# Re-spreading the expert-weight splitting over the cross-attention steps and the FFN chunks

A Trainium2 kernel in raw Bass, reviewed for correctness before it was run.

## The reference

~~~python
import numpy as np
import jax
import jax.numpy as jnp
def _softmax(x, axis=-1):
    return jax.nn.softmax(x, axis=axis)
def _gelu(x):
    return jax.nn.gelu(x, approximate=True)
def _silu(x):
    return jax.nn.silu(x)
def _sigmoid(x):
    return jax.nn.sigmoid(x)
def _layernorm(x, axis=-1, eps=1e-05):
    m = jnp.mean(x, axis=axis, keepdims=True)
    v = jnp.var(x, axis=axis, keepdims=True)
    return (x - m) / jnp.sqrt(v + eps)
def _scatter_add(tgt, idx, src, axis=0):
    return tgt.at[idx].add(src)
def _segment_sum(src, seg, n):
    return jax.ops.segment_sum(src, seg, n)
kernel_name = 'mk_xattn_ffn_d1_seqx_r4_17b2b6'
def setup_inputs(seed: int=0):
    np.random.seed(seed)
    _w = jnp.asarray
    def _rec_inputs():
        import jax
        import jax.numpy as jnp
        _rk = jax.random.key(seed)
        x = 7.22e-05 + 1 * jax.random.normal(jax.random.fold_in(_rk, 1), (1, 2048, 256), jnp.float32)
        _lenS = 2048 - jax.random.randint(jax.random.fold_in(_rk, 7), (1,), 0, max(1, 2048 // 4) + 1, jnp.int32)
        _lenS2 = 1601 - jax.random.randint(jax.random.fold_in(_rk, 8), (1,), 0, max(1, 1601 // 4) + 1, jnp.int32)
        _ctx_1024P = jax.random.normal(jax.random.fold_in(_rk, 11), (1, 16, 256), jnp.float32)
        _ctx_1024c = jax.random.dirichlet(jax.random.fold_in(_rk, 511), 0.3 * jnp.ones((16,), jnp.float32), (1, 1601))
        _ctx_1024t = jnp.einsum('bsk,bkd->bsd', _ctx_1024c, _ctx_1024P)
        _ctx_1024t = _ctx_1024t * jax.lax.rsqrt(jnp.mean(jnp.square(_ctx_1024t)) + 1e-12) * 0.953939
        ctx_1024 = 4.13588e-05 + 0.999923 * (_ctx_1024t + 0.3 * jax.random.normal(jax.random.fold_in(_rk, 611), (1, 1601, 256), jnp.float32))
        return (x, ctx_1024)
    x, ctx_1024 = _rec_inputs()
    def _L0_xattn_setup():
        import jax, jax.numpy as jnp
        import numpy as np
        B, S, D, DFF = (4, 512, 256, 1024)
        EPS = 1e-05
        def layernorm(x, gamma, beta):
            mu = jnp.mean(x, axis=-1, keepdims=True)
            var = jnp.var(x, axis=-1, keepdims=True)
            return (x - mu) * jax.lax.rsqrt(var + EPS) * gamma + beta
        def attention(Q, K, V, causal):
            d_k = Q.shape[-1]
            scores = jnp.einsum('bqd,bkd->bqk', Q, K) / jnp.sqrt(jnp.asarray(d_k, Q.dtype))
            if causal:
                q_len, k_len = (scores.shape[-2], scores.shape[-1])
                mask = jnp.tril(jnp.ones((q_len, k_len), dtype=bool))
                scores = jnp.where(mask[None], scores, jnp.asarray(-jnp.inf, scores.dtype))
            w = jax.nn.softmax(scores, axis=-1)
            return jnp.einsum('bqk,bkd->bqd', w, V)
        key = jax.random.key(seed)
        ks = jax.random.split(key, 12)
        sd = 0.02
        return {'y': jax.random.normal(ks[0], (B, S, D), jnp.float32), 'Z': jax.random.normal(ks[1], (B, S, D), jnp.float32), 'w1': jax.random.normal(ks[2], (D, DFF), jnp.float32) * sd, 'b1': jnp.zeros((DFF,), jnp.float32), 'w2': jax.random.normal(ks[3], (DFF, D), jnp.float32) * sd, 'b2': jnp.zeros((D,), jnp.float32), 'g1': jnp.ones((D,), jnp.float32), 'beta1': jnp.zeros((D,), jnp.float32), 'g2': jnp.ones((D,), jnp.float32), 'beta2': jnp.zeros((D,), jnp.float32), 'g3': jnp.ones((D,), jnp.float32), 'beta3': jnp.zeros((D,), jnp.float32)}
    _L0_xattn_all = _L0_xattn_setup()
    _L0_xattn_in = {k: v for k, v in _L0_xattn_all.items() if k in ('w1', 'b1', 'w2', 'b2', 'g1', 'beta1', 'g2', 'beta2', 'g3', 'beta3')}
    del _L0_xattn_all
    def _L0_ffn_setup():
        import jax, jax.numpy as jnp
        import numpy as np
        TOP_K = 2
        key = jax.random.key(seed)
        k0, k1, k2, k3, k4 = jax.random.split(key, 5)
        B, S, H, I, E = (1, 1024, 256, 512, 8)
        hidden_states = jax.random.normal(k0, (B, S, H), dtype=jnp.float32)
        wg = jax.random.normal(k1, (E, H), dtype=jnp.float32) * 0.02
        w1 = jax.random.normal(k2, (E, I, H), dtype=jnp.float32) * 0.02
        w3 = jax.random.normal(k3, (E, I, H), dtype=jnp.float32) * 0.02
        w2 = jax.random.normal(k4, (E, H, I), dtype=jnp.float32) * 0.02
        return {'hidden_states': hidden_states, 'wg': wg, 'w1': w1, 'w3': w3, 'w2': w2}
    _L0_ffn_all = _L0_ffn_setup()
    _L0_ffn_in = {k: v for k, v in _L0_ffn_all.items() if k in ('wg', 'w1', 'w3', 'w2')}
    del _L0_ffn_all
    return {'x': x, 'ctx_1024': ctx_1024, 'L0_xattn_w1': _L0_xattn_in['w1'], 'L0_xattn_b1': _L0_xattn_in['b1'], 'L0_xattn_w2': _L0_xattn_in['w2'], 'L0_xattn_b2': _L0_xattn_in['b2'], 'L0_xattn_g1': _L0_xattn_in['g1'], 'L0_xattn_beta1': _L0_xattn_in['beta1'], 'L0_xattn_g2': _L0_xattn_in['g2'], 'L0_xattn_beta2': _L0_xattn_in['beta2'], 'L0_xattn_g3': _L0_xattn_in['g3'], 'L0_xattn_beta3': _L0_xattn_in['beta3'], 'L0_ffn_wg': _L0_ffn_in['wg'], 'L0_ffn_w1': _L0_ffn_in['w1'], 'L0_ffn_w3': _L0_ffn_in['w3'], 'L0_ffn_w2': _L0_ffn_in['w2']}
def reference(x, ctx_1024, L0_xattn_w1, L0_xattn_b1, L0_xattn_w2, L0_xattn_b2, L0_xattn_g1, L0_xattn_beta1, L0_xattn_g2, L0_xattn_beta2, L0_xattn_g3, L0_xattn_beta3, L0_ffn_wg, L0_ffn_w1, L0_ffn_w3, L0_ffn_w2):
    import jax
    import jax.numpy as jnp
    def _L0_xattn_ref(y, Z, w1, b1, w2, b2, g1, beta1, g2, beta2, g3, beta3):
        import jax, jax.numpy as jnp
        import numpy as np
        B, S, D, DFF = (4, 512, 256, 1024)
        EPS = 1e-05
        def layernorm(x, gamma, beta):
            mu = jnp.mean(x, axis=-1, keepdims=True)
            var = jnp.var(x, axis=-1, keepdims=True)
            return (x - mu) * jax.lax.rsqrt(var + EPS) * gamma + beta
        def attention(Q, K, V, causal):
            d_k = Q.shape[-1]
            scores = jnp.einsum('bqd,bkd->bqk', Q, K) / jnp.sqrt(jnp.asarray(d_k, Q.dtype))
            if causal:
                q_len, k_len = (scores.shape[-2], scores.shape[-1])
                mask = jnp.tril(jnp.ones((q_len, k_len), dtype=bool))
                scores = jnp.where(mask[None], scores, jnp.asarray(-jnp.inf, scores.dtype))
            w = jax.nn.softmax(scores, axis=-1)
            return jnp.einsum('bqk,bkd->bqd', w, V)
        sa = attention(y, y, y, causal=True)
        y = layernorm(y + sa, g1, beta1)
        ca = attention(y, Z, Z, causal=False)
        y = layernorm(y + ca, g2, beta2)
        h = jax.nn.relu(jnp.einsum('bsd,df->bsf', y, w1) + b1)
        ff = jnp.einsum('bsf,fd->bsd', h, w2) + b2
        y = layernorm(y + ff, g3, beta3)
        return y
    def _L0_ffn_ref(hidden_states, wg, w1, w3, w2):
        import jax, jax.numpy as jnp
        import numpy as np
        TOP_K = 2
        orig_shape = hidden_states.shape
        H = orig_shape[-1]
        E = wg.shape[0]
        x = hidden_states.reshape(-1, H)
        router_logits = x @ wg.T
        probs = jax.nn.softmax(router_logits, axis=-1)
        topk_w, topk_idx = jax.lax.top_k(probs, TOP_K)
        topk_w = topk_w / jnp.sum(topk_w, axis=-1, keepdims=True)
        expert_w = jnp.sum(jax.nn.one_hot(topk_idx, E, dtype=x.dtype) * topk_w[..., None], axis=1)
        h1 = jnp.einsum('th,eih->tei', x, w1)
        h3 = jnp.einsum('th,eih->tei', x, w3)
        y = jnp.einsum('tei,ehi->teh', jax.nn.silu(h1) * h3, w2)
        out = jnp.einsum('te,teh->th', expert_w, y)
        return out.reshape(orig_shape)
    x = x + _L0_xattn_ref(_layernorm(x, axis=-1), ctx_1024, L0_xattn_w1, L0_xattn_b1, L0_xattn_w2, L0_xattn_b2, L0_xattn_g1, L0_xattn_beta1, L0_xattn_g2, L0_xattn_beta2, L0_xattn_g3, L0_xattn_beta3)
    x = x + _L0_ffn_ref(_layernorm(x, axis=-1), L0_ffn_wg, L0_ffn_w1, L0_ffn_w3, L0_ffn_w2)
    return x
_drawn_inputs = setup_inputs
def setup_inputs(seed=0):
    import zlib
    import numpy as np
    out = dict(_drawn_inputs(seed))
    spreads = {'L0_xattn_b1': (0.0, 0.362),
     'L0_xattn_b2': (0.0, 0.1),
     'L0_xattn_g1': (1.0, 0.2),
     'L0_xattn_beta1': (0.0, 0.1),
     'L0_xattn_g2': (1.0, 0.2),
     'L0_xattn_beta2': (0.0, 0.1),
     'L0_xattn_g3': (1.0, 0.2),
     'L0_xattn_beta3': (0.0, 0.1)}
    factors = {'L0_ffn_wg': 7.48, 'L0_ffn_w1': 6.58, 'L0_ffn_w3': 6.507, 'L0_ffn_w2': 6.51}
    for name, (base, spread) in spreads.items():
        noise = np.random.default_rng([zlib.crc32(name.encode()), seed]).standard_normal(out[name].shape)
        drawn = base * np.exp(spread * noise) if base else spread * noise
        out[name] = jnp.asarray(drawn.astype(out[name].dtype))
    for name, factor in factors.items():
        out[name] = (out[name] * factor).astype(out[name].dtype)
    return out
~~~

## The kernel before

This version passed the check below.

Parts that the change does not touch are left out, as marked.

~~~python
import numpy as np
import concourse.bass as bass
from concourse import mybir
from contextlib import ExitStack
F32, F16, U32, I32 = mybir.dt.float32, mybir.dt.float16, mybir.dt.uint32, mybir.dt.int32
ALU = mybir.AluOpType
ACT = mybir.ActivationFunctionType
X = mybir.AxisListType.X
P = 128
S, D = 2048, 256
L = 1601
DFF = 1024
NE, NI = 8, 512
TOP = 2
NT = S // P
KD = D // P
NZ = -(-L // P)
ZR = L - (NZ - 1) * P
KF = DFF // P
KI = NI // P
CH = 4 * P
TB = 4
NB = NT // TB
def full_tiles(blocks):
    return -(-(blocks * TB * TOP * P - NE * (P - 1)) // P)
PHASES = ((NB - 2, 0, full_tiles(NB - 2)),
          (NB - 1, full_tiles(NB - 2), full_tiles(NB - 1)),
          (NB, full_tiles(NB - 1), (TOP * S + NE * (P - 1)) // P))
EPS = 1e-5
WS = 64.0
SM = float(D) ** -0.5
MASKED = -60000.0
GS = 1024.0
SELF_SHIFT = -6.0
NP = KD * 2 + KI * D // CH
NJ = (TOP * S + NE * (P - 1)) // P
BL = NT
PW = 832
PARTS = ((0, 0), (0, 1), (1, 0))
RING, AHEAD, BEHIND = 4, 6, 3
LEAD = 2
SPARE = 4
def xattn_ffn_moe(nc, x, z, zT, w1, w2, wgT, we, b1, rows, out):
    with ExitStack() as ctx:
        def sb(name, shape, dt=F32):
            return ctx.enter_context(nc.sbuf_tensor(name, shape, dt))
        def sem(name):
            return ctx.enter_context(nc.semaphore(name))
        hrow = nc.dram_tensor("hrow", (S + SPARE * P, 2 * D), F16, kind="Internal").ap()
# ... lines 50 to 72 left out
        NA = NE * NP * 2 * CH
        DV = D + 8
# ... lines 75 to 92 left out
        ROW = 3328
        TURNS = ((0, 1024), (1024, 2048), (2048, ROW))
# ... lines 95 to 148 left out
        rem = sb("rem", [P, NE])
        taken = sb("taken", [P, NE])
        more = sb("more", [P, NE])
        skip = sb("skip", [P, NE])
        def q_row(t):
            return stage[:, t % 2, CH:PW].bitcast(F16)[:, :2 * D]
        def inside(buf, at, shape, dt=F32):
            n = int(np.prod(shape[1:]))
            v = buf[:].rearrange("p a b -> p (a b)")[:, at:at + n].bitcast(dt)
            names = " ".join("abc"[:len(shape) - 1])
            return v.rearrange(f"p ({names}) -> p {names}", **{k: d for k, d in zip("abc", shape[1:])})
        lg = inside(u, 0, [P, TB, NE])
        top = inside(u, 32, [P, TB, 8])
        topi = inside(u, 64, [P, TB, 8], U32)
        oh = inside(u, 96, [P, TOP, TB, NE])
        slot = inside(u, 160, [P, TB, NE])
        prod = inside(u, 192, [P, TB, NE])
        jump = inside(u, D, [P, PHASES[2][2] - PHASES[2][1], NE - 1])
        used = inside(nrm, 0, [P, NE, NT])
        upto = inside(nrm, 128, [P, NE, NE])
        past = inside(nrm, D, [P, PHASES[2][2] - PHASES[2][1], NE - 1])
        tabf = inside(qst, 0, [P, 2, NJ])
        tab = inside(qst, 2 * NJ, [P, 2, NJ], U32)
        ridx = inside(qst, 4 * NJ, [P, NJ], U32)
        rgate = inside(qst, 5 * NJ, [P, NJ])
        differ = inside(qst, 6 * NJ, [P, NJ])
        before = inside(qst, 7 * NJ, [P, NJ], U32)
        tkey = inside(qst, 8 * NJ, [P, NJ])
        N2 = PHASES[2][2] - PHASES[2][1]
        padi = inside(qst, 9 * NJ, [P, 24])
        padded = inside(qst, 9 * NJ + 24, [P, N2])
        gf = inside(qst, 9 * NJ + 48, [P, TB, TOP])
        slotf = inside(qst, 9 * NJ + 56, [P, TB, TOP])
        sloti = inside(qst, 9 * NJ + 64, [P, TB, TOP], U32)
        rowi = inside(qst, 9 * NJ + 72, [P, TB, TOP], U32)
        euler = inside(qst, 504, [P, TB])
        minus = inside(qst, 508, [P, TB])
        bsum = inside(qst, 9 * NJ + 80, [P, NE])
        keys = inside(qst, 9 * NJ + 89, [P, NT, TOP])
        flat16 = qst[:].rearrange("p a b -> p (a b)").bitcast(F16)
        run = flat16[:, 18 * NJ + 242:18 * NJ + 242 + NB * NE].rearrange("p (j e) -> p j e", e=NE)
        places = flat16[:, 18 * NJ + 274:18 * NJ + 274 + NT * TOP].rearrange("p (t c) -> p t c", c=TOP)
        def hot_rows(j):
            at = j * TB * TOP * P if j < NB - 1 else 5120
            return ph[:, at:at + TB * TOP * P].rearrange("p (k r) -> p k r", r=P)
        def pairs_of(p):
            return PHASES[p][0] * TB * TOP
        def hot_tiles(p):
            n = PHASES[p][2] - PHASES[p][1]
            return ph[:, 6144:6144 + pairs_of(p) * n].rearrange("p (k n) -> p k n", n=n)
        def spread(p):
            n = PHASES[p][2] - PHASES[p][1]
            home = ph[:, 6848:7424] if p < 2 else xin[:].rearrange("p q m d -> p (q m d)").bitcast(F16)
            return home[:, :pairs_of(p) * 3 * n].rearrange("p (k a n) -> p k a n", a=3, n=n)
        ps = [ctx.enter_context(nc.psum_tensor(f"ps{n}", [P, CH], F32)) for n in range(8)]
        C_CH = -(-L // CH)
        CW = [CH] * (C_CH - 1) + [L - CH * (C_CH - 1)]
        psT = ps[4:6]
        psO = ps[6:8]
        psQ = ps[2:4]
        acc = ps[4:8]
        p16 = probT[:, 1].rearrange("p a t c -> p (a t c)").rearrange("p (s a c) -> p s a c", s=4, a=2)
        names = """vec_in b1_in x_pair x_in0 x_in1 x_in2 x_in3 consts fill_made z_in0 z_in1 z_in2 z_in3 stage_in0 stage_in1 st_hi st_lo
            l0_stat l0_agg l0_var l0_rstd l0_nrm l0_vhi l0_vlo l0_tr l0_hi l0_lo
            s_scores s_exp s_lo s_pv s_rinv s_u s_stat s_agg s_var s_rstd s_nrm s_gam s_y
            c_scores c_cmax c_nmax c_bias c_exp c_lo c_t00 c_t01 c_t02 c_t10 c_t11 c_t12 c_pv c_rsum c_rinv c_u c_stat c_agg c_var
            c_rstd c_nrm c_gam c_y c_qtr c_qhi c_qlo c_q0 c_q1
            f_ytr f_yhi f_ylo f_up f_hi f_lo f_dn f_down f_xb
            n_yb n_u n_stat n_agg n_var n_rstd n_nrm n_gam n_cen n_x1 x2_in0 x2_in1
            m_stat m_agg m_var m_rstd m_h m_hhi m_hlo h_tr h_cp h_half r_logit r_lg r_rk r_used r_dl r_exp r_val r_cho r_rank r_run
            h_out x1_out fill_out r_count r_tab r_next r_made r_listed r_list chain links_p
            e_x0 e_x1 e_x2 e_x3 e_a0 e_a1 e_a2 e_a3 e_xtr e_xcp e_up e_sil e_act e_ahi e_alo e_down e_y
            e_add0 e_add1 e_add2 e_add3 e_ltr e_lcp""".split()
        sm = {n: sem(n) for n in names}
        SLOTS = 4
        def slot_of(q, n, r=P):
            return stage[:r, q, :n] if q < 2 else prob[:r, 1, (q - 2) * PW:(q - 2) * PW + n]
        def wide(n, a=None):
            return (lambda q: slot_of(q, n)) if a is None else \
                   (lambda q: slot_of(q, n).rearrange("p (a n) -> p a n", a=a))
        pieces = []
        for t in range(0, NZ - 1, 2):
            pieces.append((z[t * P:(t + 2) * P, :].rearrange("(a p) d -> p a d", p=P), wide(2 * D, 2),
                           zs[:, 0, t:t + 2, :], zs[:, 1, t:t + 2, :], 1.0))
        pieces.append((z[(NZ - 1) * P:L, :], lambda q: slot_of(q, D, ZR), zs[:ZR, 0, NZ - 1, :],
                       zs[:ZR, 1, NZ - 1, :], 1.0))
        for k in range(KD):
            for a, b in ((0, L // 2), (L // 2, L)):
                pieces.append((zT[k * P:(k + 1) * P, a:b], wide(b - a), zTs[:, 0, k, a:b], zTs[:, 1, k, a:b], 1.0))
        N_Z = len(pieces)
        for k in range(KD):
            for a in range(0, DFF, CH):
                pieces.append((w1[k * P:(k + 1) * P, a:a + CH], wide(CH), w1s[:, 0, k, a:a + CH],
                               w1s[:, 1, k, a:a + CH], WS))
        for k in range(0, KF, 2):
            pieces.append((w2[k * P:(k + 2) * P, :].rearrange("(a p) d -> p a d", p=P), wide(2 * D, 2),
                           w2s[:, 0, k:k + 2, :], w2s[:, 1, k:k + 2, :], WS))
        pieces.append((wgT.rearrange("(k p) e -> p k e", p=P), wide(KD * NE, KD), wgs[:, 0], wgs[:, 1], WS))
        def expert_piece(n):
            return (we[n, :, :] if isinstance(n, int) else we[bass.ds(n, 1), :, :].rearrange("a p c -> p (a c)"),
                    wide(CH), ew[:, n, 0, :], ew[:, n, 1, :], WS)
        N_SELF = 2 * NT - 4
        first = 2 * NP
        for n in range(first, first + N_SELF - len(pieces)):
            pieces.append(expert_piece(n))
        second = n + 1
        assert first >= FREE0
        assert second - 1 + NT - 1 < FREE1
        rest = list(range(second + NT - 1, NE * NP))
        def wait(eng, name, n):
            eng.wait_ge(sm[name], n)
        def self_load(sp, g):
            if g >= SLOTS:
                wait(sp, "st_lo", g - SLOTS + 1)
            sp.dma_start(pieces[g][1](g % SLOTS), pieces[g][0]).then_inc(sm[f"z_in{g % SLOTS}"], 16)
        def self_hi(act_, g):
            wait(act_, f"z_in{g % SLOTS}", 16 * (g // SLOTS + 1))
            nc.scalar.activation(pieces[g][2], pieces[g][1](g % SLOTS), ACT.Copy, scale=pieces[g][4]
                                 ).then_inc(sm["st_hi"], 1)
        def split_load(sp, piece, g, q):
            sp.wait_ge(sm["st_lo"], g - 1)
            sp.dma_start(piece[1](q), piece[0]).then_inc(sm[f"stage_in{q}"], 16)
        def split_hi(act_, piece, g, q):
            act_.wait_ge(sm[f"stage_in{q}"], 8 * (g - (N_SELF + q)) + 16)
            nc.scalar.activation(piece[2], piece[1](q), ACT.Copy, scale=piece[4]).then_inc(sm["st_hi"], 1)
        def split_lo(dve, piece, g, q):
            dve.wait_ge(sm["st_hi"], g + 1)
            nc.vector.scalar_tensor_tensor(piece[3], piece[1](q), piece[4], piece[2], ALU.mult,
                                           ALU.subtract).then_inc(sm["st_lo"], 1)
        cross = list(range(first)) + list(range(second, second + NT - 1))
        STEP_PIECES = (0, 1, 2, 2, 2, 1, 0, 2, 0, 2, 0, 2, 0, 1, 0, 0)
        CHUNK_PIECES = {0: (3, 4, 5, 6), 1: (3, 5, 6, 7), 2: (3, 5, 6, 7)}
        assert sum(STEP_PIECES) + sum(map(len, CHUNK_PIECES.values())) == len(cross)
        def split_cross(fn, eng, n):
            fn(eng, expert_piece(cross[n]), N_SELF + n, n % 2)
        def step_from(i):
            return sum(STEP_PIECES[:i]) + sum(len(CHUNK_PIECES[u]) for t, u in FIRST.items() if t < i)
        def chunk_from(u):
            return sum(STEP_PIECES[:4 * u + 6]) + sum(len(CHUNK_PIECES[b]) for b in range(u))
        def split_step(fn, eng, i):
            for m in range(step_from(i), step_from(i) + STEP_PIECES[i]):
                split_cross(fn, eng, m)
        def split_chunk(fn, eng, u, f):
            if f in CHUNK_PIECES[u]:
                split_cross(fn, eng, chunk_from(u) + CHUNK_PIECES[u].index(f))
        G_FF = N_SELF + len(cross)
        in_zT = -(-(z0 + 2 * NZ * D) // (2 * CH))
        rest = [n for n in rest if n >= in_zT] + [n for n in rest if n < in_zT]
        R_ZT = NE * NP - in_zT
        REST_AT = {3: {0: 1, 1: 2, 2: 3, 3: 4, 5: 5, 6: 6, 7: 7}, 4: {1: 8, 3: 9, 5: 10, 6: 11, 7: 12}}
        assert len(rest) == 13
        PLACES = 10
        def rest_place(m):
            n = m % PLACES
            if n < 4:
                return prob[:, 0, n * CH:(n + 1) * CH], f"z_in{n}", 16 * (N_SELF // SLOTS + m // PLACES + 1)
            if n < 6:
                q = (G_FF + n) % 2
                return stage[:, q, :CH], f"stage_in{q}", 16 * ((G_FF - N_SELF + 1 - q) // 2 + 1)
            return prob[:, 1, (n - 6) * CH:(n - 5) * CH], f"x_in{n - 6}", 32
        def rest_load(sp, m):
            n = m % PLACES
            if m >= PLACES:
                wait(sp, "st_lo", G_FF + m - PLACES + 1)
            elif 4 <= n < 6:
                wait(sp, "st_lo", G_FF + n - 5)
            else:
                wait(sp, "f_up", 3 * KF)
                for p in range(len(TURNS)):
                    sp.wait_ge(sm[f"c_t{n // 6}{p}"], 16 * (NT // 2))
            place, name, _ = rest_place(m)
            sp.dma_start(place, expert_piece(rest[m])[0]).then_inc(sm[name], 16)
        def rest_hi(act_, m):
            piece = expert_piece(rest[m])
            place, name, count = rest_place(m)
            wait(act_, name, count)
            nc.scalar.activation(piece[2], place, ACT.Copy, scale=piece[4]).then_inc(sm["st_hi"], 1)
        def rest_lo(dve, m):
            piece = expert_piece(rest[m])
            wait(dve, "st_hi", G_FF + m + 1)
            nc.vector.scalar_tensor_tensor(piece[3], rest_place(m)[0], piece[4], piece[2], ALU.mult,
                                           ALU.subtract).then_inc(sm["st_lo"], 1)
        def bridge_dve():
            nc.vector.memset(bridge[:, 0:1], 0.0)
        def bridge_pool(col):
            nc.gpsimd.tensor_tensor(bridge[:, col:col + 1], expo[:, 0:1], expo[:, 0:1], ALU.mult)
        UNITS = ((0, 0, TB), (1, 0, TB), (2, 0, TB), (3, 0, 2), (3, 2, 2))
        AFTER = {5: 0, 9: 1, 13: 2, NT - 1: 3}
        AFTER_OF = {u: i for i, u in AFTER.items()}
        FIRST = {5: 0, 9: 1, 13: 2}
        FIRST_OUT = (8, 12)
        X_AT = ((), (0,), (1,), (2,), (3,), (4,), (5,), (6,), (7,), (8,), (9,), (10,), (11, 12, 13), (14, 15), ())
        def cols(u):
            return slice(0, UNITS[u][2] * P)
        GROUPS = []
        for j in range(NB):
            for k in range(TB * j + 1):
                GROUPS.append((j, [(k, 0, 0)]))
            GROUPS.append((j, [(TB * j + 1, 1, 0), (TB * j + 3, 3, 3 * P)]))
            GROUPS.append((j, [(TB * j + 2, 2, 0)]))
        NG = len(GROUPS)
        LAG = 2
        LAST_OF = [max(n for n, (j, _) in enumerate(GROUPS) if j == b) for b in range(NB)]
        def width_of(parts):
            return sum((TB - t0) * P for _, t0, _ in parts)
        L0_TRANS = {1: 1, 5: 2, 12: 3}
        L0_STATS = {2: 2, 9: 3}
        L0_NORM = {3: 2, 10: 3}
        L0_LOS = {1: 1, 5: 2, 12: 3}
        L0_VLO = {2: 1, 6: 2, 13: 3}
        S_ROWS = {LAST_OF[j] + LAG: j for j in range(NB - 1)}
        S_NORM = {LAST_OF[j] + LAG + 2: j for j in range(NB - 1)}
        FILL_AT = 8
        Q_AT = LAST_OF[2] + 3
        C_EARLY_AT = NG - 3
        SELF_PIECES = {7: 1}
        SELF_PIECES.update({s: 1 + s % 2 for s in range(14, 22)})
        SELF_PIECES.update({s: 2 - s % 2 for s in range(25, 33)})
        SELF_PIECES.update({s: 1 for s in range(33, NG)})
        assert sum(SELF_PIECES.values()) == N_SELF
        def pieces_at(s):
            n = sum(SELF_PIECES[b] for b in SELF_PIECES if b < s)
            return range(n, n + SELF_PIECES.get(s, 0))
        H_AT, LOGITS_AT, RANKS_AT = 8, 9, 10
        LISTS_AT = {5: 1, RANKS_AT + 4: 2}
        E_LOOP = 16
        ACT_END = 14
        def psY(u, k):
            return (psO[k] if u == 4 else psT[k])[:, :UNITS[u][2] * P]
        def q_cols(t):
            return psQ[t][:, P:P + D] if t < 2 else psT[0][:, :D]
        def psU(f):
            return ps[f % 3]
        def spare(n):
            return 2 - 2 * (n % 2)
        def h_bank(j, half):
            return ps[3] if j < NB - 1 else ps[spare(H_AT) + half]
        def lg_cols(j):
            return ps[3][:, P:P + TB * NE] if j < NB - 1 else ps[spare(LOGITS_AT)][:, :TB * NE]
        def rk_cols(j):
            if j < 2:
                return ps[3][:, P + TB * NE:P + 2 * TB * NE]
            return (psO[1] if j == 2 else ps[spare(RANKS_AT) + 1])[:, :TB * NE]
        def count_cols(p):
            return (ps[3], psO[1], ps[spare(RANKS_AT)])[p][:, CH - NE:]
        def list_cols(p):
            bank = ps[3] if p == 0 else ps[spare([n for n in LISTS_AT if LISTS_AT[n] == p][0])]
            return bank[:, :3 * (PHASES[p][2] - PHASES[p][1])]
        def last_bank(a):
            return ps[2 - 2 * ((NJ - 1) % 2) + a][:].bitcast(F16)[:, :CH]
        def x_bank(s):
            return psT[s % 2][:, D:].bitcast(F16)
        block = ctx.enter_context(nc.Block())
        def store_x1(sp, j, tiles):
            wait(sp, "n_x1", j + 1)
            for n in tiles:
                sp.dma_start(out[n * P:(n + 1) * P, :], y[:, n, :]).then_inc(sm["x1_out"], 16)
        def store_h(sp, j):
            wait(sp, "m_hlo", j + 1)
            sp.dma_start(hrow[j * TB * P:(j + 1) * TB * P, :].rearrange("(m p) c -> p m c", p=P),
                         hs.rearrange("p m a d -> p m (a d)")).then_inc(sm["h_out"], 16)
        @block.sync
        def _(sp):
# ... lines 412 to 456 left out
            for i in range(NT - 1):
                if i + 3 < NT:
                    q_turn(i + 3)
                turn(i + 1, 0)
                loads(step_from(i), step_from(i) + STEP_PIECES[i])
                turn(i + 1, 1)
                turn(i + 1, 2)
# ... lines 464 to 469 left out
                if i in FIRST:
                    u = FIRST[i]
                    if u:
                        store_h(sp, u - 1)
                    loads(chunk_from(u), chunk_from(u) + len(CHUNK_PIECES[u]))
                    if u == 2:
                        for m in range(6):
# ... lines 477 to 734 left out
        def _(act_):
# ... lines 736 to 819 left out
            def ffn(u):
                j = UNITS[u][0]
                for f in range(KF):
# ... lines 823 to 825 left out
                    if u < 3:
                        split_chunk(split_hi, act_, u, f)
                    if u == 4 and f == 5:
                        h_hi(2)
# ... lines 830 to 1297 left out
        def _(dve):
# ... lines 1299 to 1382 left out
            ROWS = (residual, row_stats, row_aggr, row_var)
# ... lines 1384 to 1440 left out
            for s in range(NG):
# ... lines 1442 to 1454 left out
                for n in pieces_at(s):
                    split_lo(dve, pieces[n], n, n % SLOTS)
                if s == Q_AT:
                    q_lo(0)
# ... lines 1459 to 1488 left out
            def c_step(i):
                q = i % 2
                split_step(split_lo, dve, i)
                late = [later(c_max, i + 2, q, c) for c in range(C_CH)] if i + 2 < NT else []
                own = [later(f, "c_", i, q) for f in ROWS]
# ... lines 1494 to 1519 left out
                if i == 0:
                    s_norm(NB - 1)
            def y_lo(un):
                for k in range(KD):
                    wait(dve, "f_yhi", KD * un + k + 1)
                    v.tensor_tensor(ybT(un, 1, k)[:, cols(un)], psY(un, k), ybT(un, 0, k)[:, cols(un)],
                                    ALU.subtract).then_inc(sm["f_ylo"], 1)
            def hid_lo(un, f):
                n, w = un * KF + f, UNITS[un][2] * P
                wait(dve, "f_hi", n + 1)
                v.tensor_tensor(hidT[:, 1, n % 4, :w], psU(f)[:, :w], hidT[:, 0, n % 4, :w],
# ... lines 1531 to 1606 left out
                    wait(dve, "r_count", j)
                v.tensor_tensor(slot, rk_cols(j).rearrange("p (m e) -> p m e", m=TB),
                                ebase[:].unsqueeze(1).broadcast_to([P, TB, NE]), ALU.add).then_inc(sm["r_rk"], 1)
            def place(j):
                wait(dve, "r_rk", j + 1)
                b = slice(j * TB, (j + 1) * TB)
                link(v.tensor_tensor(oh, oh, slot.unsqueeze(1).broadcast_to([P, TOP, TB, NE]), ALU.mult))
                link(v.tensor_reduce(slotf.rearrange("p m c -> p c m"), oh, X, ALU.add))
                link(v.tensor_copy(sloti, slotf))
                link(v.tensor_scalar(rowi, sloti, P - 1, None, ALU.bitwise_and))
                v.tensor_copy(places[:, b, :], rowi)
                link(v.tensor_tensor(keys[:, b, :], sloti, rowi, ALU.subtract))
            def rows_hot(j):
                b = slice(j * TB, (j + 1) * TB)
                k = TB * TOP
                dve.wait_ge(sm["c_pv"], NT - 1 if j < 2 else NT)
                link(v.tensor_tensor(hot_rows(j), iotaP[:].unsqueeze(1).broadcast_to([P, k, P]),
                                     places[:, b, :].rearrange("p t c -> p (t c)").unsqueeze(2).broadcast_to([P, k, P]),
                                     ALU.is_equal))
            def tiles_hot(p):
                _, n0, n1 = PHASES[p]
                k, n = pairs_of(p), n1 - n0
                dve.wait_ge(sm["c_pv"], NT)
                link(v.scalar_tensor_tensor(hot_tiles(p), tkey[:, n0:n1].unsqueeze(1).broadcast_to([P, k, n]), float(P),
                                            keys.rearrange("p t c -> p (t c)")[:, :k].unsqueeze(2).broadcast_to([P, k, n]),
                                            ALU.mult, ALU.is_equal))
            def spread_vals(p, which=range(3)):
                _, n0, n1 = PHASES[p]
                k, n = pairs_of(p), n1 - n0
                wait(dve, "r_val", PHASES[p][0])
                for a in which:
                    r = v.tensor_tensor(spread(p)[:, :, a, :], hot_tiles(p),
                                        vals[:, a].rearrange("p t c -> p (t c)")[:, :k].unsqueeze(2).broadcast_to([P, k, n]),
                                        ALU.mult)
                if which[-1] == 2:
                    r.then_inc(sm["r_made"], 1)
            def list_read(p):
                _, n0, n1 = PHASES[p]
                wait(dve, "r_listed", p + 1)
                o = list_cols(p).rearrange("p (a n) -> p a n", a=3)
                v.tensor_scalar(rgate[:, n0:n1], o[:, 1, :], 1.0 / (GS * WS), None, ALU.mult)
                if p < 2:
                    link(v.tensor_scalar(ridx[:, n0:n1], o[:, 0, :], -1.0, None, ALU.add))
                else:
                    link(v.scalar_tensor_tensor(padded, o[:, 0, :], 0.0, padi[:, :n1 - n0], ALU.is_equal, ALU.mult))
                    link(v.scalar_tensor_tensor(ridx[:, n0:n1], o[:, 0, :], -1.0, padded, ALU.add, ALU.add))
                v.scalar_tensor_tensor(rgate[:, n0:n1], o[:, 2, :], 1.0 / (GS * WS), rgate[:, n0:n1], ALU.mult,
                                       ALU.add).then_inc(sm["r_list"], 1)
            def table_counts(p):
                wait(dve, "r_count", p + 1)
                if p < 2:
                    dve.wait_ge(sm["c_y"], 14 + 2 * p)
                cut = cuts if p == 2 else cutf
                v.tensor_tensor(used, count_cols(p).unsqueeze(2).broadcast_to([P, NE, NT]),
                                cut[:].unsqueeze(1).broadcast_to([P, NE, NT]), ALU.is_gt).then_inc(sm["r_used"], 1)
            def table_starts(p):
                _, n0, n1 = PHASES[p]
                nj, n = n1 - n0, NE - 1
                pa = past[:, :nj, :]
                wait(dve, "r_used", p + 1)
                link(v.tensor_reduce(ntile[:], used, X, ALU.add))
                if p:
                    link(v.tensor_tensor(rem[:], ntile[:], taken[:], ALU.subtract))
                else:
                    link(v.tensor_copy(rem[:], ntile[:]))
                link(v.tensor_tensor(upto, rem[:].unsqueeze(1).broadcast_to([P, NE, NE]), tri8[:], ALU.mult))
                link(v.tensor_reduce(icum[:], upto, X, ALU.add))
                link(v.tensor_tensor(pa, icum[:, :n].unsqueeze(1).broadcast_to([P, nj, n]),
                                     jot[:, :nj].unsqueeze(2).broadcast_to([P, nj, n]), ALU.is_le))
            def table_keys(p):
                _, n0, n1 = PHASES[p]
                nj, n = n1 - n0, NE - 1
                pa, ju, at = past[:, :nj, :], jump[:, :nj, :], slice(n0, n1)
                if p:
                    link(v.scalar_tensor_tensor(skip[:, :n], rem[:, :n], -1.0, more[:, :n], ALU.mult, ALU.add))
                else:
                    link(v.tensor_scalar(skip[:], rem[:], -1.0, float(BL), ALU.mult, ALU.add))
                link(v.tensor_tensor(ju, pa, skip[:, :n].unsqueeze(1).broadcast_to([P, nj, n]), ALU.mult))
                link(v.tensor_reduce(tabf[:, 1, at], ju, X, ALU.add))
                if p:
                    link(v.scalar_tensor_tensor(tkey[:, at], tabf[:, 1, at], taken[:, 0:1], jot[:, :nj], ALU.add, ALU.add))
                else:
                    link(v.tensor_tensor(tkey[:, at], tabf[:, 1, at], jot[:, :nj], ALU.add))
            def table_experts(p):
                _, n0, n1 = PHASES[p]
                at = slice(n0, n1)
                link(v.tensor_reduce(tabf[:, 0, at], past[:, :n1 - n0, :], X, ALU.add))
                v.tensor_scalar(tab[:, 0, at], tabf[:, 0, at], float(NP), None, ALU.mult).then_inc(sm["r_tab"], 1)
            def table_rest(p):
                _, n0, n1 = PHASES[p]
                nj, n = n1 - n0, NE - 1
                link(v.tensor_tensor(differ[:, n0 + 1:n1], tabf[:, 0, n0 + 1:n1], tabf[:, 0, n0:n1 - 1], ALU.not_equal))
                v.scalar_tensor_tensor(before[:, n0 + 1:n1], differ[:, n0 + 1:n1], 16.0, adds[:, n0:n1 - 1],
                                       ALU.mult, ALU.add).then_inc(sm["r_next"], 1)
                if p < 2:
                    link(v.tensor_tensor(more[:], rem[:], icum[:], ALU.subtract))
                    link(v.tensor_scalar(more[:], more[:], float(nj), 0.0, ALU.add, ALU.max))
                    if p:
                        link(v.tensor_tensor(more[:], more[:], rem[:], ALU.min))
                        link(v.tensor_tensor(taken[:], taken[:], more[:], ALU.add))
                    else:
                        link(v.tensor_tensor(taken[:], more[:], rem[:], ALU.min))
                    link(v.scalar_tensor_tensor(more[:, :n], taken[:, 1:], float(BL), taken[:, :n], ALU.add,
                                                ALU.subtract))
            def moments(j):
                for m in range(TB):
                    out_stats(j, m)
                out_moments(j)
            for i in range(NT - 1):
                q = i % 2
                if i not in AFTER:
                    c_step(i)
                    continue
                un = AFTER[i]
                split_step(split_lo, dve, i)
                c_los(i + 1, 0)
                y_lo(un)
                for c in range(1, C_CH):
                    c_los(i + 1, c)
                residual("c_", i, q)
                sums("c_", 1 - q, C_CH, i + 1, C_CH * (i + 2))
                if i + 4 < NT:
                    q_lo(i + 4)
                hid_lo(un, 0)
                if un:
                    h_lo(un - 1)
                row_stats("c_", i, q)
                hid_lo(un, 1)
                row_aggr("c_", i, q)
                row_var("c_", i, q)
                hid_lo(un, 2)
                for f in range(3, KF):
                    hid_lo(un, f)
                    split_chunk(split_lo, dve, un, f)
                    if un and f == 5:
                        choose_read(un - 1)
                        choose(un - 1)
                    if un and f == 7:
                        place_read(un - 1)
                        if un == 2:
                            table_counts(0)
                            table_starts(0)
                if un:
                    place(un - 1)
                c_max(i + 2, q, 2)
                c_max(i + 2, q, 0)
                for m in range(TB):
                    out_tile(un, m)
                c_max(i + 2, q, 1)
                c_max(i + 2, q, 3)
                c_bias(i + 2, q)
            i, q = NT - 1, (NT - 1) % 2
            for f in range(5):
                hid_lo(3, f)
                if f == 0:
                    out_stats(2, 0)
                    out_stats(2, 1)
                    rest_lo(dve, 0)
                if f == 1:
                    out_stats(2, 2)
                    out_stats(2, 3)
                    out_moments(2)
                if f in REST_AT[3]:
                    rest_lo(dve, REST_AT[3][f])
            table_keys(0)
            table_experts(0)
            for f in ROWS:
                f("c_", i, q)
            hid_lo(3, 5)
            hid_lo(3, 6)
            hid_lo(3, 7)
            rows_hot(0)
            y_lo(4)
            for f in range(5, KF):
                if f in REST_AT[3]:
                    rest_lo(dve, REST_AT[3][f])
            for f in range(KF):
                hid_lo(4, f)
                if f == 0:
                    rows_hot(1)
                if f == 1:
                    tiles_hot(0)
                    spread_vals(0)
                if f == 2:
                    list_read(0)
                    for m in range(TB):
                        x1_stats(2, m)
                    x1_aggr(2)
                if f == 3:
                    for m in range(2):
                        out_tile(NB - 1, m)
                if f == 4:
                    h_norm(2)
                if f == 5:
                    h_lo(2)
                if f in REST_AT[4]:
                    rest_lo(dve, REST_AT[4][f])
            table_rest(0)
            for m in range(2, TB):
                out_tile(NB - 1, m)
            choose_read(2)
            choose(2)
            def gated(n, q):
                dve.wait_ge(sm["e_sil"], n + 1)
                v.scalar_tensor_tensor(ps[2 * q + 1][:], ps[2 * q + 1][:], 1.0 / WS, sil[:, q, :], ALU.mult,
                                       ALU.mult).then_inc(sm["e_act"], 1)
            def act_lo(n, s):
                dve.wait_ge(sm["e_ahi"], n + 1)
                v.tensor_tensor(arow[:, s, 1, :], ps[2 * (s % 2) + 1][:], arow[:, s, 0, :],
                                ALU.subtract).then_inc(sm["e_alo"], 1)
            def weighted(n, s):
                dve.wait_ge(sm["e_down"], n + 1)
                if n == ACT_END - BEHIND:
                    wait(dve, "e_y", n)
                dve.wait_ge(sm[f"e_add{s}"], 4 * (n - s))
                v.tensor_scalar(ys[:, s, :], psO[s % 2][:, :D], rgate[:, n:n + 1], None,
                                ALU.mult).then_inc(sm["e_y"], 1)
            def e_step(n, s, out=None):
                o = n - BEHIND if out is None else out
                gated(n, s % 2)
                weighted(o, o % RING)
                act_lo(n, s)
            j = NB - 1
            for m in range(TB):
                out_stats(j, m)
            gated(0, 0)
            out_moments(j)
            act_lo(0, 0)
            gated(1, 1)
            place_read(2)
            table_counts(1)
            act_lo(1, 1)
            place(2)
            table_starts(1)
            for n in range(2, E_LOOP):
                if LISTS_AT.get(n) == 1:
                    list_read(1)
                gated(n, n % 2)
                if n == H_AT:
                    wait(dve, "h_tr", 2 * NB)
                    v.tensor_copy(hT[:, 2:4].rearrange("p m a k c -> p (m a k c)"),
                                  h_bank(j, 1)[:].bitcast(F16)).then_inc(sm["h_half"], 1)
                if n == LOGITS_AT:
                    choose_read(j)
                if n == RANKS_AT:
                    place_read(j)
                    table_counts(2)
                if LISTS_AT.get(n) == 2:
                    list_read(2)
                if n >= ACT_END:
                    weighted(n - BEHIND, (n - BEHIND) % RING)
                act_lo(n, n % RING)
                if n == 2:
                    table_keys(1)
                    rows_hot(2)
                if n == 3:
                    tiles_hot(1)
                    spread_vals(1)
                    centre(j, (0, 1))
                if n == 4:
                    centre(j, (2, 3))
                    first_out(j)
# ... lines 1869 to 1903 left out
def kernel(**inputs):
# ... lines 1905 to 1925 left out
    args = [nc.dram_tensor(k, v.shape, mybir.dt.from_np(v.dtype), kind="ExternalInput").ap()
            for k, v in arrays.items()]
    out = nc.dram_tensor("out", (S + SPARE * P, D), F32, kind="ExternalOutput").ap()
# ... lines 1929 to 1932 left out
~~~

## The change

Expert weights are staged in fp32 and split into an fp16 high part on ScalarE and an fp16 low part on VectorE, in the shadow of cross-attention. The change moves part of that work out of the attention steps and into the feed-forward chunks. Steps now carry at most one piece each, nine in all, and the three chunks carry seven, six and five pieces. VectorE gains splitting points at chunk positions 1 and 2 so that it can follow the new table.

~~~diff
--- before.py
+++ after.py
@@ -275,10 +275,10 @@
             dve.wait_ge(sm["st_hi"], g + 1)
             nc.vector.scalar_tensor_tensor(piece[3], piece[1](q), piece[4], piece[2], ALU.mult,
                                            ALU.subtract).then_inc(sm["st_lo"], 1)
         cross = list(range(first)) + list(range(second, second + NT - 1))
-        STEP_PIECES = (0, 1, 2, 2, 2, 1, 0, 2, 0, 2, 0, 2, 0, 1, 0, 0)
-        CHUNK_PIECES = {0: (3, 4, 5, 6), 1: (3, 5, 6, 7), 2: (3, 5, 6, 7)}
+        STEP_PIECES = (0, 0, 1, 1, 1, 0, 1, 1, 1, 1, 0, 1, 1, 0, 0, 0)
+        CHUNK_PIECES = {0: (1, 2, 3, 4, 5, 6, 7), 1: (2, 3, 4, 5, 6, 7), 2: (2, 3, 4, 6, 7)}
         assert sum(STEP_PIECES) + sum(map(len, CHUNK_PIECES.values())) == len(cross)
         def split_cross(fn, eng, n):
             fn(eng, expert_piece(cross[n]), N_SELF + n, n % 2)
         def step_from(i):
@@ -1733,9 +1733,11 @@
                 row_stats("c_", i, q)
                 hid_lo(un, 1)
                 row_aggr("c_", i, q)
                 row_var("c_", i, q)
+                split_chunk(split_lo, dve, un, 1)
                 hid_lo(un, 2)
+                split_chunk(split_lo, dve, un, 2)
                 for f in range(3, KF):
                     hid_lo(un, f)
                     split_chunk(split_lo, dve, un, f)
                     if un and f == 5:
~~~

## The check

The check is the build for the chip, then a run in the instruction-level simulator with its race detector on. The run must end, and the outputs must be finite and agree with the reference within bounds. The ways it can end:

A. it passes
B. a data race: two accesses to the same memory (SBUF, PSUM or DRAM) that nothing orders, a PSUM bank conflict among them
C. a semaphore race: a wait that different increments can meet, or an increment or clear that is not ordered with a wait and can change what the wait sees
D. deadlock or hang: instructions wait on each other for ever, whether the build finds the cycle, the simulator stops, or the run times out
E. NaN or inf turns up in an output or on the way
F. wrong values: finite, but they differ from the reference by more than the check allows
G. a read of memory that was never written or still holds another tile's data, or an access out of bounds
H. the build refuses the kernel: no space, an operand or instruction that the hardware rules do not allow, or a check of the builder such as low-precision accumulation
I. the chip stops the program with an error

## The review, before the run

**Counts.** `NP` is 6, so there are 48 expert pieces. `N_SELF` is 28 and the first 20 entries of `pieces` are not expert weights, so `first` = 12 and `second` = 20. `cross` holds 12 + 15 = 27 pieces. The new `STEP_PIECES` sums to 9 and the chunks to 7 + 6 + 5 = 18, so the assert holds. `G_FF` stays 55, so the counts in `rest_place` and `rest_load` do not move.

**Index order.**
- Steps 2, 3, 4 take 0, 1, 2. `chunk_from(0)` = 3, so chunk 0 takes 3..9.
- Steps 6 to 9 take 10..13. `chunk_from(1)` = 7 + 7 = 14, so chunk 1 takes 14..19.
- Steps 11 and 12 take 20 and 21. `chunk_from(2)` = 9 + 13 = 22, so chunk 2 takes 22..26.

There is no gap and no repeat, and `step_from` agrees at every boundary.

**ACT against DVE.** ScalarE calls `split_chunk(split_hi, act_, u, f)` for every `f` in `range(KF)` when `u < 3`. Before the change, VectorE called its half only for `f` from 3. Entries 1 and 2 would have been skipped there, leaving `st_lo` short. The two added calls cover exactly those positions, and no chunk uses position 0. `un` is 0, 1 or 2 in this loop, since `range(NT - 1)` excludes step 15, so `CHUNK_PIECES[un]` exists. Both engines take pieces in ascending order, as `st_hi >= g + 1` needs.

**Stage slots.** Piece n uses `stage[:, n % 2, :CH]`. A load waits for `st_lo` at `g - 1`, so piece g-2 has been read by VectorE, and by ScalarE before it through `st_hi`. The `stage_in` threshold is 16k + 16 for the k-th piece of a slot, and only one load per slot is in flight. `q_row` uses columns `CH:PW`, which are disjoint. The last pieces still finish at step 13, f = 7, so the `G_FF + n - 5` waits for `rest` pieces 4 and 5 are still met.

**Aliased `ew` space.** Compared piece by piece, almost every write moves later or stays put: piece 0 from step 1 to 2, piece 8 from f=3 to f=6, piece 14 from step 9 to f=2 of that step. Only piece 24 (expert piece 32) moves earlier, from f=5 to f=4 of chunk 2. The assert `second - 1 + NT - 1 < FREE1` covers that space. Expert matmuls come after the `rest` pieces, so lateness is harmless.

**Deadlock.** This place deserves the least trust. SP makes each chunk's own `loads` call only after `turn(i + 1, 2)` and, for u > 0, `store_h(sp, u - 1)`.
- The turns need the high and low parts of tile i+1. VectorE finishes `c_los(i + 1, c)` before `hid_lo(un, 0)`, hence before the new waits. ScalarE must have done those exponentials before it can run through `ffn`.
- `store_h` waits for `m_hlo`, which `h_lo(un - 1)` raises between `hid_lo(un, 0)` and `hid_lo(un, 1)`. The first piece of chunks 1 and 2 is at f=2, after that. ScalarE's `h_hi` for these units is not shown. It would have to sit after f=2's split to close a cycle.
- Chunk 0 now reaches f=7, so SP may be held slightly longer. Chunks 1 and 2 already ended at f=7. The `q_turn` and `turn` of the next step feed the next step's work, not this chunk.

**Newly used steps.** Steps 6, 8 and 12 carried nothing before. `c_step` handles them generically on VectorE and the SP loop is generic. ScalarE's call is hidden but was already needed at plain steps such as 2, 7 and 11. Step 6 directly follows a chunk. It is safe if ScalarE ends `ffn(0)` before step 6's split, which the step-by-step structure implies.

**Numerics and PSUM.** The same operations run on the same operands. No bank or shape changes, and the extra VectorE instructions touch only `stage` and `ew`.

Chances: A 84%, B 4%, C 1%, D 8%, E 0.5%, F 1%, G 0.5%, H 1%, I 0%.

Forecast: A

## The result

The version passed the check. It also gave the right result on a Trainium2 chip.

## An earlier try

An earlier version of this change deadlocked:

~~~text
DeadlockException: Deadlock detected!
simulate(): machine quiescent with 64 timeline(s) still parked — deadlock:
  core 0 I-12454: parked on SemWait { wait: SyncWait { sync_type: semaphore, id: 115, ant_name: Some("st_hi"), wait_mode: sem_ge_imm, wait_value: Some(34), wait_reg: None }, receive_overhead_ns: 7 }
  core 0 I-12456: parked on DeviceAcquire { device: Engine { engine: DVE, component: WAIT_STAGE }, role: OTHER, parts: DeviceParts { mask: 65535, mode: 0 } }
  core 0 I-12458: parked on DeviceAcquire { device: Engine { engine: DVE, component: WAIT_STAGE }, role: OTHER, parts: DeviceParts { mask: 65535, mode: 0 } }
  core 0 I-12460: parked on DeviceAcquire { device: Engine { engine: DVE, component: WAIT_STAGE }, role: OTHER, parts: DeviceParts { mask: 65535, mode: 0 } }
  core 0 I-12462: parked on DeviceAcquire { device: Engine { engine: DVE, component: WAIT_STAGE }, role: OTHER, parts: DeviceParts { mask: 65535, mode: 0 } }
  core 0 I-12464: parked on DeviceAcquire { device: Engine { engine: DVE, component: WAIT_STAGE }, role: OTHER, parts: DeviceParts { mask: 65535, mode: 0 } }
[cut]
~~~

From that version to this one:

~~~diff
--- before.py
+++ after.py
@@ -1728,19 +1728,21 @@
                 if i + 4 < NT:
                     q_lo(i + 4)
                 hid_lo(un, 0)
                 if un:
                     h_lo(un - 1)
                 row_stats("c_", i, q)
                 hid_lo(un, 1)
                 row_aggr("c_", i, q)
                 row_var("c_", i, q)
+                split_chunk(split_lo, dve, un, 1)
                 hid_lo(un, 2)
+                split_chunk(split_lo, dve, un, 2)
                 for f in range(3, KF):
                     hid_lo(un, f)
                     split_chunk(split_lo, dve, un, f)
                     if un and f == 5:
                         choose_read(un - 1)
                         choose(un - 1)
                     if un and f == 7:
                         place_read(un - 1)
                         if un == 2:
~~~

## Which parts matter

Each of these was run through the same check:

- the change without its part at lines 279 to 280 (from `STEP_PIECES = (0, 1, 2, 2, 2, 1, 0, 2, 0, 2, 0, 2, 0, 1, 0, 0)`) of the kernel before: passed the check
- the change without its part at lines 1737 to 1738 (from `hid_lo(un, 2)`) of the kernel before: deadlocked ("DeadlockException: Deadlock detected! / simulate(): machine quiescent with 64 timeline(s) still parked — deadlock: /   core 0 I-12454: parked on SemWait { wait: SyncWait { sync_type: semaphore, id: 115, ant_name: Some("st_hi"), wait_mode: sem_ge_imm, wait_value: Some(34), wait_reg: None }, receive_overhead_ns: 7 }")

## Why

**Two halves, one table.** ScalarE reads `CHUNK_PIECES` through `split_chunk(split_hi, act_, u, f)`, called for every `f` when `u < 3`. VectorE looks up its positions only where its code calls `split_chunk(split_lo, dve, un, f)`. Before the change that was `for f in range(3, KF):`. The new table has entries at positions 1 and 2, so VectorE needs the two added calls. The runs settle this:
- The earlier try had the new table without those calls and deadlocked. The run with lines 1737 to 1738 left out did the same.
- The run with the calls but the old table passed. The old table names neither position 1 nor 2, so `if f in CHUNK_PIECES[u]:` makes the calls empty.

**The deadlock, counted.** The stuck wait is `st_hi` at 34. `split_lo` waits for `g + 1`, so g is 33. `N_SELF` is 28, so this is cross piece 5, which chunk 0 takes at f=3.

Steps 2 to 4 have split pieces 0 to 2, so `st_lo` stands at 28 + 3 = 31. In order on each engine:
1. VectorE has no call at f=1 or f=2. It never splits pieces 3 and 4, and its next split is piece 5 at f=3.
2. SP loads piece 3 (needs `st_lo` 30), then piece 4 (needs 31), then stops at piece 5, which needs g - 1 = 32.
3. ScalarE does the high parts of pieces 3 and 4, bringing `st_hi` to 33, and then waits for piece 5's load.

VectorE waits for ScalarE, ScalarE for SP, and SP for a 32nd `st_lo`. VectorE can give that only after the wait it is parked on. With the added calls, piece 3's low part at f=1 supplies the 32nd count before VectorE reaches f=3.

Keeping only one of the two calls was not run. Without the position-2 call, the count leaves `st_lo` one short after chunk 0. In chunk 1, piece 14 would be skipped. SP would then need 42 for piece 15 with `st_lo` at 41, which gives the same ring.

**Piece order.** Chunk 0 takes 3 to 9, chunk 1 takes 14 to 19 and chunk 2 takes 22 to 26. Steps fill the rest. The total is still 27, so `G_FF` stays 55 and the thresholds for the `rest` pieces do not move. A table with another total would stop at the assert (not run).

**Stage slots.** Piece n uses `stage[:, n % 2, :CH]`. `sp.wait_ge(sm["st_lo"], g - 1)` holds its load until the slot's previous piece has been read by VectorE, which itself waited for ScalarE's read. The `stage_in` threshold counts 16 per piece of that slot. The `st_lo` count stands for the slot's previous piece only while VectorE skips no piece.

**`store_h` ahead of the loads.** For chunks 1 and 2, SP runs `store_h(sp, u - 1)` before its call `loads(chunk_from(u), chunk_from(u) + len(CHUNK_PIECES[u]))`. VectorE calls `h_lo(un - 1)`, which by its name raises `m_hlo` (its body is left out), between `hid_lo(un, 0)` and `hid_lo(un, 1)`. The first piece of those chunks is now at f=2, one position nearer. ScalarE's part of this for chunks 1 and 2 lies in lines left out, and the passing run shows only that no cycle closes there.

**Not settled.** No timing is shown, so whether the new spread is faster is unknown.

## On a chip

This version gave the right result on a Trainium2 chip, so the outcome rests on a run; its speed there is not shown. The Trainium skill's page on DMA warns that two transfers in flight on one semaphore can meet a wait too early. The code avoids that for the staged pieces with one `stage_in` semaphore per slot and the `st_lo` wait before each load.

## The review in hindsight

The forecast was right. The step that decided it was comparing the positions each engine visits: "Entries 1 and 2 would have been skipped there, leaving `st_lo` short", followed by the check that "The two added calls cover exactly those positions". The runs of the new table without those calls fail for that reason.

The review stopped at "short" and did not follow the shortage to its end, which a version that has the calls did not need. Counting to piece 5 would have shown the ring of VectorE, ScalarE and SP; of that ring the printed part of the tool's message shows the `st_hi` wait at 34.

The place it trusted least was SP's order of `turn`, `store_h` and chunk loads. That place held in the run. Its remark that ScalarE's `h_hi` would have to sit after f=2's split to close a cycle was a sound condition, left open because those lines are not printed.

## What to carry to other kernels

When a schedule table is consumed by several engines, list for each engine the positions at which it looks the table up, and check that every entry is visited by all of them. An assert on the total does not see this: the earlier try kept the total right and still deadlocked. When a step is skipped on one side, carry the semaphore values forward by number to the first load that waits on the missing increment. Here the lookups without the new entries passed, while the entries without the lookups deadlocked.
